# A change to a kernel

A Trainium2 kernel in Tile. Each change is traced through the code before it is run; then its result is given, and at the end why.

## The inputs

From the reference program:

~~~python
kernel_name = 'mk_conv_attn_hybrid_d2_conv_nchw128_12d5b2'
~~~

The reference program's inputs, by name, type and shape:

~~~text
x: float32 [4, 128, 64, 64]
L0_conv_ln_w: float32 [128]
L0_conv_ln_b: float32 [128]
L0_conv_lc_fc1_w: float32 [128, 1, 3, 3]
L0_conv_lc_fc1_b: float32 [128]
L0_conv_lc_ln_w: float32 [128]
L0_conv_lc_ln_b: float32 [128]
L0_conv_lc_fc2_w: float32 [128, 128]
L0_conv_lc_fc2_b: float32 [128]
L0_conv_in_proj_w: float32 [128, 32]
L0_conv_conv1d_w: float32 [64, 4]
L0_conv_conv1d_b: float32 [64]
L0_conv_x_proj_w: float32 [34, 64]
L0_conv_dt_proj_w: float32 [64, 2]
L0_conv_dt_proj_b: float32 [64]
L0_conv_A_log: float32 [64, 16]
L0_conv_D_skip: float32 [64]
L0_conv_out_proj_w: float32 [32, 64]
L0_conv_proj_w: float32 [128, 128]
L0_conv_proj_b: float32 [128]
L0_conv_skip_scale: float32 [1]
L1_attn_W_qkv: float32 [128, 384]
L1_attn_b_qkv: float32 [384]
L1_attn_W_proj: float32 [128, 128]
L1_attn_b_proj: float32 [128]
L1_ffn_router_w: float32 [128, 8]
L1_ffn_router_b: float32 [8]
L1_ffn_expert_w: float32 [8, 128, 128]
L1_ffn_expert_b: float32 [8, 128]
~~~

## The kernel

This version passes the check below. Lines that stand in the diff are not repeated here, as marked.

~~~python
from contextlib import ExitStack
import concourse.bass as bass
import concourse.tile as tile
from concourse import mybir
# ... lines 5 to 11 stand in the diff
AX = mybir.AxisListType
PSUM = bass.MemoryType.PSUM
DRAM = bass.MemoryType.DRAM
P = 128
C = 128
EPS = 1e-5
BLK = 512
NT = BLK // P
IMG = 64
ROWS = BLK // IMG
WP = IMG + 2
DI = 64
NST = 16
DH = 32
# ... lines 26 to 33 stand in the diff
    nc = tc.nc
    x, out = t["x"], t["out"]
    B, _, L = x.shape
    NB = L // BLK
    def pool(name, bufs=1, space=None):
        return ctx.enter_context(
            tc.tile_pool(name=name, bufs=bufs) if space is None
            else tc.tile_pool(name=name, bufs=bufs, space=space)
        )
    const = pool("const")
    small = pool("small", 4)
    lp = pool("lp", 2)
    ap = pool("ap", 2)
    psum = pool("psum", 2, PSUM)
    dram = pool("dram", 1, DRAM)
    def load(name, shape=None, src=None, once=False):
# ... lines 50 to 62 stand in the diff
    ones2, ones4 = (const.tile([P, P], F32R, name=f"ones{k}") for k in (2, 4))
    for o, k in ((ones2, 2), (ones4, 4)):
        nc.gpsimd.memset(o.bitcast(F32), 0.0)
        nc.gpsimd.memset(o[0:k, :].bitcast(F32), 1.0)
    nc.gpsimd.memset(ones4[0:2, :].bitcast(F32), 0.0)
    gmat = load("gmat")
    lnw, lnb, lcw, lcb = (load(k) for k in ("lnw", "lnb", "lcw", "lcb"))
    fc1b, fc2T, wconv = (load(k) for k in ("fc1b", "fc2T", "wconv"))
    inz, cb, dtb, dsk, sel = (load(k) for k in ("inz", "cb", "dtb", "dsk", "sel"))
    wbc = load("wbc")
    wout, projT = (load(k) for k in ("wout", "projT"))
    wq, wk, wv, bq, bk, wp = (load(k) for k in ("wq", "wk", "wv", "bq", "bk", "wp"))
    rw, ew = (load(k) for k in ("rw", "ew"))
    skip = load("skip", [P, 1], t["skip"].partition_broadcast(P))
    bv = load("bv", [P, C], t["bv"].partition_broadcast(P))
    rb = load("rb", [P, NE], t["rb"].partition_broadcast(P))
    def halves(hi, lo, src):
        nc.vector.tensor_copy(hi, src)
        nc.vector.tensor_sub(lo, src, hi.bitcast(F32))
    biases = const.tile([P, NE * C], F32R, name="biases")
    nc.gpsimd.memset(biases.bitcast(F32), 0.0)
    def bias_rows(name, r, at):
# ... lines 85 to 93 stand in the diff
                    out=biases[r + k : r + k + 1, at + a : at + a + m].bitcast(F32),
                    in_=hl[k].bitcast(F32),
                )
        return biases[:, at : at + n]
    eb = bias_rows("eb", 0, 0)
    fc2b, projb, bp = (bias_rows(k, 2, C * i) for i, k in enumerate(("fc2b", "projb", "bp")))
    inx = load("inx")
    cw = load("cw", once=True)
    nc.vector.tensor_mul(inx, inx, cw)
    amat = load("alog")
    nc.scalar.activation(amat, amat, AF.Exp)
# ... lines 105 to 111 stand in the diff
    nc.gpsimd.memset(zeros, 0.0)
    y0d = [dram.tile([C, WP * WP], F32, name=f"y0d{k}") for k in range(2)]
    xnd = [dram.tile([C, L + 3], F32, name=f"xnd{k}") for k in range(2)]
    for k in range(2):
        y = y0d[k].rearrange("p (r w) -> p r w", w=WP)
        for edge in (y[:, 0, :], y[:, WP - 1, :], y[:, :, 0], y[:, :, WP - 1]):
            nc.sync.dma_start(out=edge, in_=zeros)
        nc.sync.dma_start(out=xnd[k][:, 0:3], in_=zeros[:, 0:3])
    ones = const.tile([P, DH], F32, name="ones")
    nc.gpsimd.memset(ones, 1.0)
    vd = [
        [dram.tile([P, NT * NH, 2 * DH], F32, name=f"vd{k}_{i}") for i in range(NB)] for k in range(2)
    ]
    for v in vd[0] + vd[1]:
        nc.sync.dma_start(out=v[:, :, DH:], in_=ones[:, None, :].to_broadcast([P, NT * NH, DH]))
    class Ring:
        def __init__(self, tiles):
            self.tiles, self.at = tiles, 0
        def next(self):
            self.at += 1
            return self.tiles[(self.at - 1) % len(self.tiles)]
    vts = Ring([const.tile([P, NT, 2 * DH], F32, name=f"vt{k}") for k in range(11)])
    for v in vts.tiles:
        nc.gpsimd.memset(v[:, :, DH:], 1.0)
    shifts = Ring([const.tile([P, BLK], F32R, name=f"shift{k}") for k in range(2)])
# ... lines 137 to 161 stand in the diff
        for j in range(NT):
            nc.vector.bn_stats(out=st[:, j, :], in_=src[:, j, :])
        for j in range(NT):
            nc.vector.bn_aggr(out=mv[:, j, :], in_=st[:, j, :])
        rs = inv_sqrt(mv[:, :, 1], NT)
        mr = small.tile([P, NT], F32, name="mr")
        nc.vector.scalar_tensor_tensor(mr, mv[:, :, 0], -1.0, rs, ALU.mult, ALU.mult)
        for j in range(NT):
# ... lines 170 to 189 stand in the diff
            )
        n = len(lhs) - 1
# ... lines 192 to 234 stand in the diff
            nc.sync.dma_start(
# ... lines 236 to 244 stand in the diff
                nc.sync.dma_start(
                    out=c.rearrange("p r w -> p (r w)"),
                    in_=window(
                        y0D, 32 * g * WP * WP + WP * ROWS * i,
                        [[WP, 3], [WP * WP, 32], [1, ROWS * WP]],
                    ),
# ... lines 251 to 279 stand in the diff
                nc.sync.dma_start(
                    out=s, in_=window(
                        xnD, 32 * c * (L + 3) + i * BLK, [[1, 4], [L + 3, 32], [1, BLK]]
# ... lines 283 to 415 stand in the diff
                )
                d = dram.tile([NH, 2 * wide, DH, BLK], F32, name=f"{name}d", bufs=2 * NB)
                for k, a in enumerate((hi, lo)):
# ... lines 419 to 454 stand in the diff
            for kb in range(NB):
                k = ap.tile([P, BLK], F32R, name="k", bufs=9)
                nc.sync.dma_start(
                    out=k.bitcast(F32),
                    in_=m.kd[kb][h].rearrange("g d n -> (g d) n")[None].to_broadcast(
                        [2, 2 * DH, BLK]
# ... lines 461 to 467 stand in the diff
                vs.append(v)
            return ks, vs
        heads, queries, shift = {}, {}, {}
        ao = [dram.tile([P, NT, NH, DH], F32, name="aod", bufs=NB + 2) for _ in range(NB)]
        def row_max(h, qb):
            if qb == 0:
                heads[h] = stacks(h)
            q = ap.tile([P, BLK], F32R, name="q", bufs=3)
            nc.sync.dma_start(out=q.bitcast(F32), in_=m.qd[qb][h].rearrange("g d n -> (g d) n"))
            queries[h, qb] = q
# ... lines 478 to 484 stand in the diff
                    nc.vector.tensor_reduce(mx[:, j, kb : kb + 1], sc, AX.X, ALU.max)
                    yield
            neg = small.tile([P, NT], F32, name="neg")
# ... lines 488 to 494 stand in the diff
            ms = small.tile([2 * NT, P], F32, name="ms", bufs=2)
            nc.vector.tensor_copy(ms, ps[0 : 2 * NT, 0:P])
            s = shifts.next()
            nc.sync.dma_start(
                out=s[0:2, :].bitcast(F32).rearrange("a (j n) -> a j n", n=P), in_=ms
            )
            shift[h, qb] = s
# ... lines 502 to 513 stand in the diff
                )
                pT = ap.tile([P, BLK], F32, name="pT", bufs=4)
                nc.scalar.activation(pT, sc, AF.Exp, scale=ATT_SCALE)
                pTs.append((pT, vs[kb][:, j, :]))
                if k % 2:
                    for u in range(2):
                        pT, v = pTs[u]
                        nc.tensor.matmul(
                            av[64 * u : 64 * u + 64, :], lhsT=v, rhs=pT, start=k == 1, stop=k == n - 1
# ... lines 523 to 531 stand in the diff
            nc.vector.reciprocal(rden, sums[:, :, DH : DH + 1])
            ah = ap.tile([P, NT, DH], F32, name="ah", bufs=2)
            nc.vector.tensor_mul(ah, sums[:, :, 0:DH], rden.to_broadcast([P, NT, DH]))
            nc.sync.dma_start(out=ao[qb][:, :, h, :], in_=ah)
        def finished(qb):
# ... lines 537 to 555 stand in the diff
                    start=True, stop=True,
                )
            lg = routed("lg")
            nc.vector.tensor_add(
                lg, ps[:, 0 : NT * NE].rearrange("p (j e) -> p j e", e=NE),
                rb[:, None, :].to_broadcast(wide),
            )
            mx = routed("mxe", 1)
            nc.vector.tensor_reduce(mx, lg, AX.X, ALU.max)
            pr = routed("pr")
            nc.vector.tensor_sub(pr, lg, mx.to_broadcast(wide))
            nc.scalar.activation(pr, pr, AF.Exp)
            nc.vector.tensor_reduce(mx, pr, AX.X, ALU.add)
            nc.vector.reciprocal(mx, mx)
            nc.vector.tensor_mul(pr, pr, mx.to_broadcast(wide))
            revb = rev[:, None, :].to_broadcast(wide)
            def largest(src, tag):
                top, f, pick = routed(f"top{tag}", 1), routed(f"f{tag}", 1), routed(f"pick{tag}")
                nc.vector.tensor_reduce(top, src, AX.X, ALU.max)
                nc.vector.tensor_tensor(pick, src, top.to_broadcast(wide), ALU.is_equal)
                nc.vector.tensor_mul(pick, pick, revb)
                nc.vector.tensor_reduce(f, pick, AX.X, ALU.max)
                nc.vector.tensor_tensor(pick, pick, f.to_broadcast(wide), ALU.is_equal)
                return top, pick
            top1, pick1 = largest(pr, 1)
            rest = routed("rest")
            nc.vector.scalar_tensor_tensor(rest, pick1, -2.0, pr, ALU.mult, ALU.add)
            top2, pick2 = largest(rest, 2)
            nc.vector.tensor_add(pick1, pick1, pick2)
            nc.vector.tensor_mul(pr, pr, pick1)
# ... lines 586 to 596 stand in the diff
                        ex, lhsT=xf[:, j * P : (j + 1) * P], rhs=ewf[:, s], start=False, stop=True
                    )
                    for k in range(NE // 2):
                        e = NE // 2 * u + k
                        nc.vector.scalar_tensor_tensor(
# ... lines 602 to 636 stand in the diff
    c0 = {k[len("L0_conv_") :]: a for k, a in f.items() if k.startswith("L0_conv_")}
    def col(a):
        return a.reshape(-1, 1)
    def row(a):
        return a.reshape(1, -1)
    def twice(a):
        return np.concatenate([a, a])
    def zeros(*s):
        return np.zeros(s, np.float32)
    wconv = zeros(3, 32, NG, 3, 32)
    fc1 = c0["lc_fc1_w"].reshape(NG, 32, 3, 3)
    for k in range(32):
        wconv[:, k, :, :, k] = fc1[:, k].transpose(1, 0, 2)
    inx = np.concatenate([c0["in_proj_w"][:DI].T] * 4)
    inz = zeros(P, DI)
    inz[96:] = c0["in_proj_w"][DI:].T
    cw = np.repeat(c0["conv1d_w"].T, 32, axis=0)
    wout, wbc = zeros(2, DI, 2, 32), zeros(2, DI, 2, NST, 2)
    xdt, dtT = zeros(4, P), zeros(4, P)
    for c in range(2):
        d = slice(DI * c, DI * c + DI)
        wout[c, :, c] = c0["out_proj_w"].T
        wbc[c, :, c] = c0["x_proj_w"][2:].reshape(2, NST, DI).transpose(2, 1, 0)
        xdt[2 * c : 2 * c + 2, d] = c0["x_proj_w"][:2]
        dtT[2 * c : 2 * c + 2, d] = c0["dt_proj_w"].T
    alog = c0["A_log"].reshape(2, 4, 8, NST).transpose(3, 2, 1, 0).reshape(P, 4, 2)
    sel = zeros(NST, 8, 4, 32)
    for g in range(4):
        for k in range(8):
            sel[:, k, g, 8 * g + k] = 1.0
    w = f["L1_attn_W_qkv"].reshape(C, C, 3)
    bw = f["L1_attn_b_qkv"].reshape(C, 3)
    x = f["x"]
    laid = {
        "x": x.reshape(x.shape[0], C, -1),
        "gmat": np.kron(np.eye(C // 4), np.full((4, 4), 0.25)).astype(np.float32),
        "lnw": col(c0["ln_w"]), "lnb": col(c0["ln_b"]),
        "lcw": col(c0["lc_ln_w"]), "lcb": col(c0["lc_ln_b"]),
        "wconv": wconv.reshape(96, NG, 3, 32), "fc1b": col(c0["lc_fc1_b"]),
        "fc2T": c0["lc_fc2_w"].T, "fc2b": row(c0["lc_fc2_b"]),
        "inx": inx, "inz": inz, "cw": cw, "cb": col(twice(c0["conv1d_b"])),
        "xdt": xdt, "dtT": dtT, "dtb": col(twice(c0["dt_proj_b"])),
        "wbc": wbc.reshape(P, 64), "alog": alog, "sel": sel.reshape(P, 4, 32),
        "dsk": col(twice(c0["D_skip"])), "wout": wout.reshape(P, 64),
        "projT": c0["proj_w"].T, "projb": row(c0["proj_b"]), "skip": c0["skip_scale"],
        "wq": w[:, :, 0], "wk": w[:, :, 1], "wv": w[:, :, 2],
        "bq": col(bw[:, 0]), "bk": col(bw[:, 1]), "bv": bw[:, 2],
        "wp": f["L1_attn_W_proj"], "bp": row(f["L1_attn_b_proj"]),
        "rw": f["L1_ffn_router_w"], "rb": f["L1_ffn_router_b"],
        "ew": f["L1_ffn_expert_w"].transpose(1, 0, 2), "eb": row(f["L1_ffn_expert_b"]),
    }
    return {k: np.ascontiguousarray(a) for k, a in laid.items()}
def kernel(**inputs):
    import concourse.bacc as bacc
    from concourse.bass_utils import run_bass_kernel_spmd
    laid = _laid_out(inputs)
    nc = bacc.Bacc("TRN2", target_bir_lowering=False, num_devices=1)
    t = {
        k: nc.dram_tensor(f"in_{k}", a.shape, mybir.dt.from_np(a.dtype), kind="ExternalInput").ap()
        for k, a in laid.items()
    }
    t["out"] = nc.dram_tensor("out", laid["x"].shape, F32, kind="ExternalOutput").ap()
    with tile.TileContext(nc, schedule_with_timeline_sim=True) as tc:
        conv_mamba_attn_moe_kernel(tc, t)
    r = run_bass_kernel_spmd(nc, [{f"in_{k}": a for k, a in laid.items()}], core_ids=[0])
    return r.results[0]["out"].reshape(inputs["x"].shape)
~~~

## The check

Each version is built for the chip and then run in the instruction-level simulator with its race detector on. The run must end, and the outputs must be finite and agree with the reference within bounds. A version can fail by a data race, a semaphore race, a deadlock, NaN or inf, wrong values, a read of memory that it has not written, or a refusal by the build. The simulator fills memory that was never written with NaN and refuses most reads of bytes that still belong to an earlier tile. Tile gives a tile its slot at its first write; tiles of one tag take their slots in the order in which the code first writes them, while other ready work may be reordered; a deadlock over slots is found when the kernel is built.

## Change 1, to the kernel above

~~~diff
--- before.py
+++ after.py
@@ -5,7 +5,6 @@
 from concourse.masks import make_identity
 from concourse._compat import with_exitstack
 F32 = mybir.dt.float32
-I32 = mybir.dt.int32
 F32R = mybir.dt.float32r
 AF = mybir.ActivationFunctionType
 ALU = mybir.AluOpType
@@ -26,8 +25,9 @@
 NH = 4
 NE = 8
 NG = C // 32
-TMP = 9
-L0_STEPS = 520
+BANKS = {"sc1": 2, "sc2": 2, "av": 1, "y": 1, "wk": 1, "da": 1}
+L0_STEPS = 800
+LEAD = 10
 ATT_SCALE = 1.0 / (128.0**0.5)
 @with_exitstack
 def conv_mamba_attn_moe_kernel(ctx: ExitStack, tc: tile.TileContext, t: dict):
@@ -50,13 +50,15 @@
         src = t[name] if src is None else src
         shape = list(shape or src.shape)
         w = (
-            lp.tile(shape, F32, tag="tmp", name=f"w_{name}", bufs=TMP) if once
+            lp.tile(shape, F32, tag="tmpI", name=f"w_{name}", bufs=5) if once
             else const.tile(shape, F32, name=f"w_{name}")
         )
         nc.sync.dma_start(out=w, in_=src)
         return w
     ident = const.tile([P, P], F32, name="ident")
     make_identity(nc, ident)
+    mhalf = const.tile([P, NT], F32, name="mhalf")
+    nc.gpsimd.memset(mhalf, -0.5)
     rev = const.tile([P, NE], F32, name="rev")
     for e in range(NE):
         nc.gpsimd.memset(rev[:, e : e + 1], float(NE - e))
@@ -85,9 +87,9 @@
         n = t[name].shape[-1]
         for a in range(0, n, BLK):
             m = min(n - a, BLK)
-            row = lp.tile([1, BLK], F32, tag="tmp", name="row", bufs=TMP)[:, 0:m]
+            row = lp.tile([1, BLK], F32, tag="tmpI", name="row", bufs=5)[:, 0:m]
             nc.sync.dma_start(out=row, in_=t[name][:, a : a + m])
-            hl = [lp.tile([1, BLK], F32R, tag="tmp", name="hl", bufs=TMP)[:, 0:m] for _ in range(2)]
+            hl = [lp.tile([1, BLK], F32R, tag="tmpI", name="hl", bufs=5)[:, 0:m] for _ in range(2)]
             halves(*hl, row)
             for k in range(2):
                 nc.sync.dma_start(
@@ -105,7 +107,7 @@
     nc.vector.tensor_scalar_mul(amat, amat, -1.0)
     xdt, dtT = load("xdt", once=True), load("dtT", once=True)
     wdt = const.tile([P, P], F32, name="wdt")
-    pw = psum.tile([P, BLK], F32, tag="wk", name="pw")
+    pw = psum.tile([P, BLK], F32, tag="wk", name="pw", bufs=BANKS["wk"])
     nc.tensor.matmul(pw[:, 0:P], lhsT=xdt, rhs=dtT, start=True, stop=True)
     nc.vector.tensor_copy(wdt, pw[:, 0:P])
     zeros = const.tile([P, WP], F32, name="zeros")
@@ -137,25 +139,25 @@
     for s in shifts.tiles:
         nc.gpsimd.memset(s.bitcast(F32), 0.0)
     state = const.tile([P, 2, 4, 4], F32, name="state")
-    def work(name, shape=(P, BLK)):
-        return psum.tile(list(shape), F32, tag="wk", name=name)
-    def tmp(name, shape=(P, BLK), dt=F32, where=lp):
-        n = TMP if where is lp else 4
-        return where.tile(list(shape), dt, tag="tmp", name=name, bufs=n)
+    class Place:
+        def __init__(self, name, bufs, pool, bank="wk"):
+            self.name, self.bufs, self.pool, self.bank = name, bufs, pool, bank
+        def tmp(self, name, shape=(P, BLK), dt=F32):
+            return self.pool.tile(list(shape), dt, tag=f"tmp{self.name}", name=name, bufs=self.bufs)
+        def work(self, name, shape=(P, BLK)):
+            return bank(self.bank, name, shape)
+        def at(self, bank):
+            return Place(self.name, self.bufs, self.pool, bank)
+    def bank(tag, name, shape=(P, BLK)):
+        return psum.tile(list(shape), F32, tag=tag, name=name, bufs=BANKS[tag])
+    F, Lc, I, Cl = (Place(n, k, lp) for n, k in (("F", 2), ("L", 2), ("I", 5), ("C", 4)))
+    A = Place("A", 3, ap)
     def inv_sqrt(var, n):
-        v = small.tile([P, n], F32, name="v")
-        nc.vector.tensor_scalar_add(v, var, EPS)
         r = small.tile([P, n], F32, name="rs")
-        nc.vector.tensor_scalar(
-            r.bitcast(I32), v.bitcast(I32), -0.5, float(0x5F3759DF), ALU.mult, ALU.add
-        )
-        s = small.tile([P, n], F32, name="sq")
-        for _ in range(4):
-            nc.vector.tensor_mul(s, r, r)
-            nc.vector.scalar_tensor_tensor(s, s, -0.5, v, ALU.mult, ALU.mult)
-            nc.vector.scalar_tensor_tensor(r, s, 1.5, r, ALU.add, ALU.mult)
+        nc.vector.tensor_scalar_add(r, var, EPS)
+        nc.gpsimd.tensor_tensor(r, r, mhalf[:, 0:n], ALU.pow)
         return r
-    def normalised(src, where, dst=None):
+    def normalised(src, at, dst=None):
         dst = src if dst is None else dst
         st = small.tile([P, NT, 6], F32, name="st")
         mv = small.tile([P, NT, 2], F32, name="mv")
@@ -170,20 +172,21 @@
             nc.scalar.activation(
                 dst[:, j, :], src[:, j, :], AF.Identity, bias=mr[:, j : j + 1], scale=rs[:, j : j + 1]
             )
-        return transposed(dst)
-    def settled(ps, where):
-        xt = tmp("xt", (P, NT, C), where=where)
+        return transposed(dst, at)
+    def settled(ps, at):
+        xt = at.tmp("xt", (P, NT, C))
         nc.scalar.copy(xt, ps)
         return xt
-    def transposed(src):
-        ps = work("ps_t")
+    def transposed(src, at):
+        ps = at.work("ps_t")
         for j in range(NT):
             nc.tensor.transpose(ps[:, j * P : (j + 1) * P], src[:, j, :], ident)
         return ps
-    def by_token(src):
-        return transposed(src.rearrange("p (j q) -> p j q", q=P)).rearrange("p (j c) -> p j c", c=C)
-    def token_major(lhs, rhs, bias=None):
-        ps = work("ps_k", (P, NT, C))
+    def by_token(src, at):
+        ps = transposed(src.rearrange("p (j q) -> p j q", q=P), at)
+        return ps.rearrange("p (j c) -> p j c", c=C)
+    def token_major(at, lhs, rhs, bias=None):
+        ps = at.work("ps_k", (P, NT, C))
         if bias is not None:
             nc.tensor.matmul(
                 ps, lhsT=ones4, rhs=bias[:, None, :].to_broadcast([P, NT, C]), start=True, stop=False
@@ -192,43 +195,60 @@
         for j in range(NT):
             for i, (a, w) in enumerate(zip(lhs, rhs)):
                 nc.tensor.matmul(
-                    ps[:, j, :], lhsT=a(j), rhs=w, start=bias is None and i == 0,
-                    stop=i == n and (bias is None or j == NT - 1),
+                    ps[:, j, :], lhsT=a[:, j * P : (j + 1) * P], rhs=w,
+                    start=bias is None and i == 0, stop=i == n and (bias is None or j == NT - 1),
                 )
         return ps
-    def cols(a):
-        return lambda j: a[:, j * P : (j + 1) * P]
     def window(d, offset, dims):
         return bass.AP(tensor=d.tensor, offset=d.offset + offset, ap=dims)
+    def together(*streams):
+        left = [[0, n, g] for n, g in streams]
+        while left:
+            s = min(left, key=lambda s: (s[0] + 0.5) / s[1])
+            s[0] += 1
+            try:
+                next(s[2])
+            except StopIteration:
+                left.remove(s)
+                continue
+            yield
     class Image:
         pass
     def layer0(b, m):
         m.td, m.qd, m.kd = [], [], []
         y0D, xnD = y0d[b % 2], xnd[b % 2]
-        def xblk(i):
-            xb = tmp("xb")
+        y0b, res, prep, gates = {}, {}, {}, {}
+        fF, fL, fI, fC = (F.at("sc1"), Lc.at("sc2"), I, Cl.at("sc1")) if b == 0 else (F, Lc, I, Cl)
+        da_banks = ("da", "av") if b == 0 else ("da",)
+        def xblk(i, at):
+            xb = at.tmp("xb")
             nc.sync.dma_start(out=xb, in_=x[b][:, i * BLK : (i + 1) * BLK])
             return xb
-        gst = small.tile([P, NB, 6], F32, name="gst")
-        for i in range(NB):
-            nc.vector.bn_stats(out=gst[:, i, :], in_=xblk(i))
-        gmv = small.tile([P, 2], F32, name="gmv")
-        nc.vector.bn_aggr(out=gmv, in_=gst)
-        gps = work("gps")
-        nc.tensor.matmul(gps[:, 0:1], lhsT=gmat, rhs=gmv[:, 0:1], start=True, stop=True)
-        gm = small.tile([P, 1], F32, name="gm")
-        nc.vector.tensor_copy(gm, gps[:, 0:1])
-        gd = small.tile([P, 1], F32, name="gd")
-        nc.vector.tensor_sub(gd, gmv[:, 0:1], gm)
-        gv = small.tile([P, 1], F32, name="gv")
-        nc.vector.scalar_tensor_tensor(gv, gd, gd, gmv[:, 1:2], ALU.mult, ALU.add)
-        gps2 = work("gps2")
-        nc.tensor.matmul(gps2[:, 0:1], lhsT=gmat, rhs=gv, start=True, stop=True)
-        gr = inv_sqrt(gps2[:, 0:1], 1)
+        def groups():
+            gst = small.tile([P, NB, 6], F32, name="gst")
+            for i in range(NB):
+                nc.vector.bn_stats(out=gst[:, i, :], in_=xblk(i, fF))
+                yield
+            gmv = small.tile([P, 2], F32, name="gmv")
+            nc.vector.bn_aggr(out=gmv, in_=gst)
+            gps = fF.work("gps")
+            nc.tensor.matmul(gps[:, 0:1], lhsT=gmat, rhs=gmv[:, 0:1], start=True, stop=True)
+            m.gm = small.tile([P, 1], F32, name="gm")
+            nc.vector.tensor_copy(m.gm, gps[:, 0:1])
+            gd = small.tile([P, 1], F32, name="gd")
+            nc.vector.tensor_sub(gd, gmv[:, 0:1], m.gm)
+            gv = small.tile([P, 1], F32, name="gv")
+            nc.vector.scalar_tensor_tensor(gv, gd, gd, gmv[:, 1:2], ALU.mult, ALU.add)
+            gps2 = fF.work("gps2")
+            nc.tensor.matmul(gps2[:, 0:1], lhsT=gmat, rhs=gv, start=True, stop=True)
+            m.gr = inv_sqrt(gps2[:, 0:1], 1)
+            yield
         def first(i):
-            gn = xblk(i)
-            nc.vector.tensor_scalar(gn, gn, gm, gr, ALU.subtract, ALU.mult)
-            ps = normalised(settled(by_token(gn), lp), lp)
+            gn = xblk(i, fF)
+            nc.vector.tensor_scalar(gn, gn, m.gm, m.gr, ALU.subtract, ALU.mult)
+            xt = settled(by_token(gn, fF), fF)
+            yield
+            ps = normalised(xt, fF)
             y0 = lp.tile([P, BLK], F32, name="y0", bufs=3)
             nc.scalar.activation(y0, ps, AF.Identity, bias=lnb, scale=lnw)
             s = 1 + ROWS * i
@@ -236,9 +256,10 @@
                 out=y0D.rearrange("p (r w) -> p r w", w=WP)[:, s : s + ROWS, 1 : 1 + IMG],
                 in_=y0.rearrange("p (r w) -> p r w", w=IMG),
             )
-            return y0
-        def local(i, y0):
-            h = work("h", (P, ROWS, IMG))
+            y0b[i] = y0
+            yield
+        def local(i):
+            y0 = y0b.pop(i)
             cs = []
             for g in range(NG):
                 c = lp.tile([96, ROWS, WP], F32, tag="cs", name="cs", bufs=4)
@@ -251,29 +272,33 @@
                 )
                 cs.append(c)
             yield
+            h = fL.work("h", (P, ROWS, IMG))
             for dc in range(3):
                 for g in range(NG):
                     nc.tensor.matmul(
                         h[32 * g : 32 * g + 32], lhsT=wconv[:, g, dc, :],
                         rhs=cs[g][:, :, dc : dc + IMG], start=dc == 0, stop=dc == 2,
                     )
-            cm = tmp("cm")
+            cm = fL.tmp("cm")
             nc.scalar.activation(cm, h.rearrange("p r w -> p (r w)"), AF.Identity, bias=fc1b)
             yield
-            ps = normalised(settled(by_token(cm), lp), lp)
-            yield
-            g = tmp("g")
+            xt = settled(by_token(cm, fL), fL)
+            yield
+            ps = normalised(xt, fL)
+            g = fL.tmp("g")
             nc.scalar.activation(g, ps, AF.Gelu, bias=lcb, scale=lcw)
-            ps = token_major([cols(g), cols(y0)], [fc2T, ident], fc2b)
-            ps = normalised(settled(ps, lp), lp)
-            yield
-            xn = tmp("xn")
+            yield
+            xt = settled(token_major(fL, [g, y0], [fc2T, ident], fc2b), fL)
+            yield
+            ps = normalised(xt, fL)
+            xn = fL.tmp("xn")
             nc.scalar.activation(xn, ps, AF.Identity, bias=lnb, scale=lnw)
             nc.sync.dma_start(out=xnD[:, 3 + i * BLK : 3 + (i + 1) * BLK], in_=xn)
-            r = lp.tile([P, BLK], F32, name="r", bufs=3)
+            r = lp.tile([P, BLK], F32, name="r", bufs=4)
             nc.vector.scalar_tensor_tensor(r, xn, skip, y0, ALU.mult, ALU.add)
-            return r
-        def inputs(i):
+            res[i] = r
+            yield
+        def prepared(i):
             xs = []
             for c in range(4):
                 s = lp.tile([P, BLK], F32, tag="xs", name="xs", bufs=4)
@@ -283,133 +308,158 @@
                     ),
                 )
                 xs.append(s)
-            m_xin, m_zs = [], []
+            yield
+            xins, gate = [], []
             for p in range(2):
-                px = work("ps_x")
-                for c in range(2):
-                    nc.tensor.matmul(
-                        px[64 * c : 64 * c + 64], lhsT=inx, rhs=xs[2 * p + c], start=True, stop=True
-                    )
-                xin = lp.tile([P, BLK], F32, name="xin", bufs=4)
-                nc.scalar.activation(xin, px, AF.Silu, bias=cb)
-                pz = work("ps_z")
-                for c in range(2):
-                    nc.tensor.matmul(
-                        pz[64 * c : 64 * c + 64], lhsT=inz, rhs=xs[2 * p + c], start=True, stop=True
-                    )
-                zs = lp.tile([P, BLK], F32, name="zs", bufs=4)
-                nc.scalar.activation(zs, pz, AF.Silu)
-                yield
-                m_xin.append(xin)
-                m_zs.append(zs)
-            ps = work("ps_bc")
+                for w, lst, bias in ((inx, xins, cb), (inz, gate, 0.0)):
+                    ps = fI.work("ps_x")
+                    for c in range(2):
+                        nc.tensor.matmul(
+                            ps[64 * c : 64 * c + 64], lhsT=w, rhs=xs[2 * p + c], start=True, stop=True
+                        )
+                    a = lp.tile([P, BLK], F32, name="xin" if w is inx else "zs", bufs=4)
+                    nc.scalar.activation(a, ps, AF.Silu, bias=bias)
+                    lst.append(a)
+                    yield
+            ps = fI.work("ps_bc")
             for p in range(2):
                 nc.tensor.matmul(
-                    ps[64 * p : 64 * p + 64], lhsT=wbc, rhs=m_xin[p], start=True, stop=True
-                )
-            bcs = tmp("bcs")
+                    ps[64 * p : 64 * p + 64], lhsT=wbc, rhs=xins[p], start=True, stop=True
+                )
+            bcs = fI.tmp("bcs")
             nc.scalar.copy(bcs, ps)
             bcd = dram.tile([P, BLK], F32, name="bcd", bufs=3)
             nc.sync.dma_start(out=bcd, in_=bcs)
-            return m_xin, m_zs, bcd
-        def steps(xin):
-            ps = work("ps_dt")
-            nc.tensor.matmul(ps, lhsT=wdt, rhs=xin, start=True, stop=True)
-            e = tmp("e")
-            nc.scalar.activation(e, ps, AF.Abs, bias=dtb)
-            nc.scalar.activation(e, e, AF.Exp, scale=-1.0)
-            ln = tmp("ln")
-            nc.scalar.activation(ln, e, AF.Ln, bias=1.0)
-            delta = tmp("delta")
-            nc.vector.tensor_scalar(delta, ps, dtb, 0.0, ALU.add, ALU.max)
-            yield
-            lost = tmp("lost")
-            nc.vector.tensor_scalar(lost, e, 1.0, -1.0, ALU.add, ALU.add)
-            nc.gpsimd.tensor_sub(lost, e, lost)
-            nc.gpsimd.tensor_add(ln, ln, lost)
-            nc.gpsimd.tensor_add(delta, delta, ln)
-            du = tmp("du")
-            nc.gpsimd.tensor_mul(du, delta, xin)
-            res = []
-            for k, a in enumerate((delta, du)):
-                d = dram.tile([32, 4, BLK], F32, name=f"dd{k}", bufs=4)
-                nc.sync.dma_start(out=d.rearrange("r q n -> q r n"), in_=a)
-                res.append(d)
-            return res
-        def mixed(i, p, xin, zs, bcd, dd, ud):
-            y = psum.tile([P, BLK], F32, name="y", bufs=1)
-            bc = []
-            for c in range(2):
-                bc.append(lp.tile([P, 2, BLK], F32, name="bc", bufs=3))
+            yield
+            prep[i] = []
+            for p in range(2):
+                xin = xins[p]
+                ps = fI.work("ps_dt")
+                nc.tensor.matmul(ps, lhsT=wdt, rhs=xin, start=True, stop=True)
+                e = fI.tmp("e")
+                nc.scalar.activation(e, ps, AF.Abs, bias=dtb)
+                delta = fI.tmp("delta")
+                nc.vector.tensor_scalar(delta, ps, dtb, 0.0, ALU.add, ALU.max)
+                nc.scalar.activation(e, e, AF.Exp, scale=-1.0)
+                ln = fI.tmp("ln")
+                nc.scalar.activation(ln, e, AF.Ln, bias=1.0)
+                lost = fI.tmp("lost")
+                nc.vector.tensor_scalar(lost, e, 1.0, -1.0, ALU.add, ALU.add)
+                yield
+                nc.gpsimd.tensor_sub(lost, e, lost)
+                nc.gpsimd.tensor_add(ln, ln, lost)
+                nc.gpsimd.tensor_add(delta, delta, ln)
+                nc.gpsimd.tensor_mul(e, delta, xin)
+                ds = []
+                for k, a in enumerate((delta, e)):
+                    d = dram.tile([32, 4, BLK], F32, name=f"dd{k}", bufs=4)
+                    nc.sync.dma_start(out=d.rearrange("r q n -> q r n"), in_=a)
+                    ds.append(d)
+                prep[i].append((xin, gate[p], bcd, ds))
+                yield
+        def mixed(i):
+            quads = [(p, g) for p in range(2) for g in range(4)]
+            tiles, bcs, gates[i] = {}, {}, []
+            def loaded(p, g):
+                _, _, bcd, ds = prep[i][p]
+                if g == 0:
+                    bcs[p] = []
+                    for c in range(2):
+                        bc = lp.tile([P, 2, BLK], F32, name="bc", bufs=3)
+                        nc.sync.dma_start(
+                            out=bc.rearrange("p a n -> p (a n)"), in_=window(
+                                bcd, (64 * p + 32 * c) * BLK, [[2 * BLK, NST], [0, 8], [1, 2 * BLK]]
+                            ),
+                        )
+                        bcs[p].append(bc)
+                uq = lp.tile([P, 4, BLK], F32, name="uq", bufs=2)
+                dq = [lp.tile([P, 2, BLK], F32, name="dq", bufs=3) for _ in range(2)]
+                tiles[p, g] = uq, dq
+                at = 8 * g * 4 * BLK
                 nc.sync.dma_start(
-                    out=bc[c].rearrange("p a n -> p (a n)"),
-                    in_=window(
-                        bcd, (64 * p + 32 * c) * BLK, [[2 * BLK, NST], [0, 8], [1, 2 * BLK]]
-                    ),
-                )
-            for g in range(4):
-                dq = lp.tile([P, 4, BLK], F32, name="dq", bufs=2)
-                uq = lp.tile([P, 4, BLK], F32, name="uq", bufs=2)
-                for q, d in ((dq, dd), (uq, ud)):
+                    out=uq.rearrange("p q n -> p (q n)"),
+                    in_=window(ds[1], at, [[0, NST], [4 * BLK, 8], [1, 4 * BLK]]),
+                )
+                for c in range(2):
                     nc.sync.dma_start(
-                        out=q.rearrange("p q n -> p (q n)"),
-                        in_=window(d, 8 * g * 4 * BLK, [[0, NST], [4 * BLK, 8], [1, 4 * BLK]]),
+                        out=dq[c].rearrange("p q n -> p (q n)"),
+                        in_=window(
+                            ds[0], at + 2 * c * BLK, [[0, NST], [4 * BLK, 8], [1, 2 * BLK]]
+                        ),
                     )
+            def times(p, g, k):
+                uq = tiles[p, g][0]
                 for c in range(2):
                     u = uq[:, 2 * c : 2 * c + 2, :]
-                    nc.gpsimd.tensor_mul(u, u, bc[c][:, 0, None, :].to_broadcast([P, 2, BLK]))
-                    for hf in range(2):
-                        q = 2 * c + hf
-                        da = work("da")
-                        nc.scalar.activation(
-                            da, dq[:, q, :], AF.Exp, scale=amat[:, g, hf : hf + 1]
-                        )
-                        nc.vector.tensor_tensor_scan(
-                            out=uq[:, q, :], data0=da, data1=uq[:, q, :],
-                            initial=0.0 if i == 0 else state[:, p, g, q : q + 1],
-                            op0=ALU.mult, op1=ALU.add,
-                        )
-                        yield
+                    nc.gpsimd.tensor_mul(u, u, bcs[p][c][:, k, None, :].to_broadcast([P, 2, BLK]))
+            loaded(*quads[0])
+            yield
+            times(*quads[0], 0)
+            yield
+            for k, (p, g) in enumerate(quads):
+                if k + 1 < len(quads):
+                    loaded(*quads[k + 1])
+                    yield
+                    times(*quads[k + 1], 0)
+                    yield
+                uq, dq = tiles[p, g]
+                if g == 0:
+                    y = bank("y", "y")
+                for q in range(4):
+                    da = bank(da_banks[q % len(da_banks)], "da")
+                    nc.scalar.activation(
+                        da, dq[q // 2][:, q % 2, :], AF.Exp, scale=amat[:, g, q % 2 : q % 2 + 1]
+                    )
+                    nc.vector.tensor_tensor_scan(
+                        out=uq[:, q, :], data0=da, data1=uq[:, q, :],
+                        initial=0.0 if i == 0 else state[:, p, g, q : q + 1],
+                        op0=ALU.mult, op1=ALU.add,
+                    )
+                    yield
                 if i < NB - 1:
                     nc.vector.tensor_copy(state[:, p, g, :], uq[:, :, BLK - 1])
-                for c in range(2):
-                    u = uq[:, 2 * c : 2 * c + 2, :]
-                    nc.gpsimd.tensor_mul(u, u, bc[c][:, 1, None, :].to_broadcast([P, 2, BLK]))
+                times(p, g, 1)
+                yield
                 for q in range(4):
                     nc.tensor.matmul(
                         y[32 * q : 32 * q + 32], lhsT=sel[:, g, :], rhs=uq[:, q, :],
                         start=g == 0, stop=g == 3,
                     )
+                if g == 3:
+                    xin, zs, _, _ = prep[i][p]
+                    nc.vector.scalar_tensor_tensor(xin, xin, dsk, y, ALU.mult, ALU.add)
+                    nc.gpsimd.tensor_mul(zs, xin, zs)
+                    gates[i].append(zs)
                 yield
-            nc.vector.scalar_tensor_tensor(xin, xin, dsk, y, ALU.mult, ALU.add)
-            nc.gpsimd.tensor_mul(zs, xin, zs)
-            return zs
-        def closed(i, gated, r):
-            o = work("o")
+        def closed(i):
+            gated, r = gates.pop(i), res.pop(i)
+            o = fC.work("o")
             for p in range(2):
                 nc.tensor.matmul(
                     o[64 * p : 64 * p + 64], lhsT=wout, rhs=gated[p], start=True, stop=True
                 )
-            cm = tmp("cm")
+            cm = fC.tmp("cm")
             nc.vector.tensor_add(cm, o, r)
             yield
-            ps = normalised(settled(by_token(cm), lp), lp)
-            yield
-            f = tmp("f")
+            xt = settled(by_token(cm, fC), fC)
+            yield
+            ps = normalised(xt, fC)
+            f = fC.tmp("f")
             nc.scalar.activation(f, ps, AF.Identity, bias=lnb, scale=lnw)
-            xb = xblk(i)
-            ps = token_major([cols(f), cols(xb)], [projT, ident], projb)
-            tr = settled(ps, lp)
+            yield
+            xb = xblk(i, fC)
+            tr = settled(token_major(fC, [f, xb], [projT, ident], projb), fC)
             td = dram.tile([P, NT * C], F32, name="td", bufs=2 * NB)
             nc.sync.dma_start(out=td, in_=tr.rearrange("p j c -> p (j c)"))
             m.td.append(td)
-            xa = tmp("xa")
-            nc.scalar.copy(xa, normalised(tr, lp, tmp("xt", (P, NT, C))))
+            yield
+            xa = fC.tmp("xa")
+            nc.scalar.copy(xa, normalised(tr, fC, fC.tmp("xt", (P, NT, C))))
             yield
             for name, w, bias, lst, wide in (("q", wq, bq, m.qd, 2), ("k", wk, bk, m.kd, 1)):
-                ps = work(f"ps_{name}")
+                ps = fC.work(f"ps_{name}")
                 nc.tensor.matmul(ps, lhsT=w, rhs=xa, start=True, stop=True)
-                hi, lo = tmp("hi", dt=F32R), tmp("lo", dt=F32R)
+                hi, lo = fC.tmp("hi", dt=F32R), fC.tmp("lo", dt=F32R)
                 nc.scalar.activation(hi, ps, AF.Identity, bias=bias)
                 nc.vector.scalar_tensor_tensor(
                     lo, ps, bias, hi.bitcast(F32), ALU.add, ALU.subtract
@@ -419,36 +469,22 @@
                     for w_ in range(wide):
                         nc.sync.dma_start(out=d[:, wide * k + w_], in_=a.bitcast(F32))
                 lst.append(d)
-            yield
-            ps = token_major([cols(xa)], [wv])
-            vs = tmp("vs", (P, NT, C))
-            nc.vector.tensor_add(vs, ps, bv[:, None, :].to_broadcast([P, NT, C]))
+                yield
+            vs = fC.tmp("vs", (P, NT, C))
+            nc.vector.tensor_add(
+                vs, token_major(fC, [xa], [wv]), bv[:, None, :].to_broadcast([P, NT, C])
+            )
             nc.sync.dma_start(
                 out=vd[b % 2][i][:, :, 0:DH], in_=vs.rearrange("p j (h d) -> p (j h) d", d=DH)
             )
-        y0b, res, prep = {}, {}, {}
-        def prepare(i):
-            xin, zs, bcd = yield from inputs(i)
-            prep[i] = []
-            for p in range(2):
-                prep[i].append((xin[p], zs[p], bcd, *(yield from steps(xin[p]))))
-        y0b[0] = first(0)
-        yield
-        y0b[1] = first(1)
-        yield
-        res[0] = yield from local(0, y0b[0])
-        yield from prepare(0)
-        for i in range(NB):
-            if i + 2 < NB:
-                y0b[i + 2] = first(i + 2)
-                yield
-            if i + 1 < NB:
-                res[i + 1] = yield from local(i + 1, y0b[i + 1])
-                yield from prepare(i + 1)
-            gated = []
-            for p in range(2):
-                gated.append((yield from mixed(i, p, *prep[i][p])))
-            yield from closed(i, gated, res[i])
+            yield
+        yield from groups()
+        for s in range(NB + 5):
+            yield from together(*[
+                (n, f(s - k)) for k, n, f in (
+                    (0, 2, first), (2, 6, local), (3, 10, prepared), (4, 75, mixed), (5, 8, closed)
+                ) if 0 <= s - k < NB
+            ])
     def layer1(b, m):
         def stacks(h):
             ks, vs = [], []
@@ -461,7 +497,7 @@
                     ),
                 )
                 ks.append(k)
-                v = ap.tile([P, NT, 2 * DH], F32, name="v", bufs=10)
+                v = ap.tile([P, NT, 2 * DH], F32, name="v", bufs=9)
                 nc.sync.dma_start(
                     out=v, in_=vd[b % 2][kb].rearrange("p (j h) d -> p j h d", h=NH)[:, :, h, :]
                 )
@@ -478,7 +514,7 @@
             mx = small.tile([P, NT, NB], F32, name="mx")
             for kb in range(NB):
                 for j in range(NT):
-                    sc = psum.tile([P, BLK], F32, name="sc1")
+                    sc = bank("sc1", "sc1")
                     nc.tensor.matmul(
                         sc, lhsT=q[:, j * P : (j + 1) * P], rhs=heads[h][0][kb], start=True, stop=True
                     )
@@ -488,7 +524,7 @@
             nc.vector.tensor_reduce(neg, mx, AX.X, ALU.max, negate=True)
             nh = small.tile([P, 2, NT], F32R, name="nh")
             halves(nh[:, 0, :], nh[:, 1, :], neg)
-            ps = work("ps_m")
+            ps = A.work("ps_m")
             nc.tensor.transpose(
                 ps[0 : 2 * NT, 0:P], nh.bitcast(F32).rearrange("p a j -> p (a j)"), ident
             )
@@ -502,12 +538,12 @@
         def attended(h, qb):
             ks, vs = heads[h]
             q, s = queries.pop((h, qb)), shift.pop((h, qb))
-            av = psum.tile([P, BLK], F32, name="av", bufs=1)
+            av = bank("av", "av")
             n = NB * NT
             pTs = []
             for k in range(n):
                 kb, j = divmod(k, NT)
-                sc = psum.tile([P, BLK], F32, name="sc2")
+                sc = bank("sc2", "sc2")
                 nc.tensor.matmul(sc, lhsT=ones2, rhs=s, start=True, stop=False)
                 nc.tensor.matmul(
                     sc, lhsT=ks[kb][:, j * P : (j + 1) * P], rhs=q, start=False, stop=True
@@ -523,9 +559,9 @@
                         )
                     pTs = []
                 yield
-            avs = tmp("avs", where=ap)
+            avs = A.tmp("avs")
             nc.scalar.copy(avs, av)
-            ps = by_token(avs).rearrange("p j (u d) -> p j d u", u=2)
+            ps = by_token(avs, A).rearrange("p j (u d) -> p j d u", u=2)
             sums = ap.tile([P, NT, 2 * DH], F32, name="sums", bufs=2)
             nc.vector.tensor_reduce(sums, ps, AX.X, ALU.add)
             rden = small.tile([P, NT, 1], F32, name="rden")
@@ -537,19 +573,19 @@
             wide = [P, NT, NE]
             def routed(name, last=NE):
                 return small.tile([P, NT, last], F32, name=name, bufs=2)
-            aT = tmp("aT", where=ap)
-            a = tmp("a", (P, NT, C), where=ap)
+            a = A.tmp("a", (P, NT, C))
             nc.sync.dma_start(
                 out=a.rearrange("p j c -> p (j c)"), in_=ao[qb].rearrange("p j h d -> p (j h d)")
             )
-            nc.scalar.copy(aT, transposed(a))
-            ps = token_major([cols(aT)], [wp], bp)
+            aT = A.tmp("aT")
+            nc.scalar.copy(aT, transposed(a, A))
+            ps = token_major(A, [aT], [wp], bp)
             tt = ap.tile([P, NT, C], F32, name="tt", bufs=2)
             nc.sync.dma_start(out=tt.rearrange("p j c -> p (j c)"), in_=m.td[qb])
             nc.vector.tensor_add(tt, ps, tt)
-            xf = ap.tile([P, BLK], F32, name="xf", bufs=2)
-            nc.scalar.copy(xf, normalised(tt, ap, tmp("xt", (P, NT, C), where=ap)))
-            ps = work("ps_r")
+            xf = ap.tile([P, BLK], F32, name="xf", bufs=1)
+            nc.scalar.copy(xf, normalised(tt, A, A.tmp("xt", (P, NT, C))))
+            ps = A.work("ps_r")
             for j in range(NT):
                 nc.tensor.matmul(
                     ps[:, j * NE : (j + 1) * NE], lhsT=xf[:, j * P : (j + 1) * P], rhs=rw,
@@ -586,11 +622,12 @@
             nc.vector.tensor_add(top1, top1, top2)
             nc.vector.reciprocal(top1, top1)
             nc.vector.tensor_mul(pr, pr, top1.to_broadcast(wide))
+            yield
             ewf = ew.rearrange("p e c -> p (e c)")
             for j in range(NT):
                 acc = tt[:, j, :]
                 for u in range(2):
-                    ex = work("ex")
+                    ex = A.work("ex")
                     s = slice(u * BLK, (u + 1) * BLK)
                     nc.tensor.matmul(ex, lhsT=ones2, rhs=eb[:, s], start=True, stop=False)
                     nc.tensor.matmul(
@@ -602,35 +639,44 @@
                             acc, ex[:, k * C : (k + 1) * C], pr[:, j, e : e + 1], acc,
                             ALU.mult, ALU.add,
                         )
-            res = tmp("res", where=ap)
-            nc.scalar.copy(res, transposed(tt))
+                    yield
+            res = A.tmp("res")
+            nc.scalar.copy(res, transposed(tt, A))
             nc.sync.dma_start(out=out[b][:, qb * BLK : (qb + 1) * BLK], in_=res)
+            yield
         order = [(h, qb) for h in range(NH) for qb in range(NB)]
         def ahead():
             for s in order:
                 yield from row_max(*s)
         maxes = ahead()
-        for _ in range(NB * NT + 10):
+        for _ in range(NB * NT + LEAD):
             next(maxes, None)
+        tail = iter(())
         for h, qb in order:
-            for _ in attended(h, qb):
+            for k, _ in enumerate(attended(h, qb)):
                 next(maxes, None)
+                if k % 3 == 2:
+                    next(tail, None)
                 yield
+            for _ in tail:
+                pass
             if h == NH - 1:
-                finished(qb)
+                tail = finished(qb)
+        for _ in tail:
+            yield
     images = [Image() for _ in range(B)]
     for _ in layer0(0, images[0]):
         pass
     for b in range(B):
         nxt = layer0(b + 1, images[b + 1]) if b + 1 < B else iter(())
-        due = 0.0
+        due, done = 0.0, 0
         for _ in layer1(b, images[b]):
             due += L0_STEPS
             while due >= NH * NB * NB * NT:
                 due -= NH * NB * NB * NT
-                next(nxt, None)
+                done += next(nxt, 1) is None
         for _ in nxt:
-            pass
+            done += 1
 def _laid_out(i):
     import numpy as np
     f = {k: np.asarray(a) for k, a in i.items()}
~~~

### Trace

1. The diff, hunk by hunk.
   - `I32` and `TMP` go. `BANKS`, `LEAD` and `L0_STEPS = 800` arrive.
   - One-shot loads and bias rows move to tag `tmpI`, 5 slots. `mhalf` is a new constant. `pw` takes the single `wk` bank.
   - `tmp`/`work` become class `Place`: tags `tmpF` 2, `tmpL` 2, `tmpI` 5, `tmpC` 4, `tmpA` 3.
   - `inv_sqrt` becomes an add plus a GpSimd `pow`.
   - `normalised`, `transposed` and `token_major` take a place; `cols` goes.
   - `layer0` becomes five stages (`first`, `local`, `prepared`, `mixed`, `closed`) run by `together`. `r` has 4 slots, and `dq` becomes two half tiles with 3 slots.
   - `layer1`: `v` 10 to 9, `xf` 2 to 1, and `finished` becomes a generator, `tail`.

2. PSUM total: 2+2+1+1+1+1 = 8 tiles of 2 KiB, exactly the eight banks. For image 0, F and C borrow `sc1`, L borrows `sc2`, and `da` alternates with `av`. All have the same tag sizes and are emitted before `layer1(0)`. Fits.

3. SBUF in bytes per partition, with L = 4096 and NB = 8, rounding small tiles to 32 B.
   - lp: y0 6144, cs 8448, r/xs/xin/zs 32768, bc 12288, uq 16384, dq 12288, tmp 13*2048 = 26624; sum 114944.
   - ap: k 18432, v 9216, q 6144, pT 8192, sums 2048, ah 1024, tt 4096, xf 2048, tmpA 6144; sum 57344.
   - const: about 33824 (vts 11264, biases, ew and shifts 4096 each, the rest small).
   - small: about 5568.
   - The total is 211680 against about 208 KiB. The Trainium skill's SBUF page gives about 208 KiB usable. Net growth is 8192-2048-1024-2048+2048-4096-256+32 = 800. It fits by about 1,200 bytes, tightly.

4. `nc.gpsimd.tensor_tensor(r, r, mhalf[:, 0:n], ALU.pow)`: is it legal? Both inputs are SBUF fp32, so the skill's ban on GpSimd touching PSUM is kept. The PSUM source `gps2` is read by the Vector add only. `mhalf` is memset over all NT columns before use. The base is variance + 1e-5, so it is positive. The Trainium skill does not say whether this engine's pow is accepted; this stays a small risk.

5. Does one `wk` bank ever hold two live tiles in one segment?
   - `first`: `settled(by_token(gn, fF), fF)` drains before its `yield`.
   - `local`: `h` drains into `cm` before the yield.
   - `prepared`: `ps_dt` is read by Abs and by `delta` before the yield.
   - `closed`: each `ps_q`/`ps_k` is read by `hi` and `lo` before the yield.
   - `finished`: `ex` is consumed before each `yield`.
   No `wk` tile crosses a yield. Only `y` and `av` do, and each has its own bank.

6. Stage slots. From `local` on, each block advances one stage per s.
   - y0: at s, `local(s-2)` reads y0[s-2]; s-1 and s are also live. 3 slots suffice; y0[s-3] was finished in stage s-1.
   - r: written at i+2, read by the first step of `closed` at i+5; at most 4.
   - zs: `closed(s-5)` step 0 has rank 0.5/8 = 0.06; `prepared` writes its first zs at 2.5/10 = 0.25. The oldest pair is read in code before the new pair needs slots; 2+2 = 4.
   - xin: 2 held by `mixed`, 2 new; 4.
   - dd, in DRAM: two of each name per block, and two blocks are live; bcd, in DRAM too: 2 live.

7. Data order. `local(i)` reads padded rows 8i to 8i+9; the last comes from `first(i+1)`, stage i+1, before stage i+2. At i = 7 the last row is the zero edge. `prepared(i)` reads columns from i*512, of which 3+i*512 onward are written by `local(i)` one stage earlier. `mixed(i)` uses `prep[i]`, filled a stage earlier. `range(NB + 5)` reaches `closed(7)` at s = 12.

8. Temporary tags. `prepared` uses bcs, e, delta, ln, lost: 5, and the second p reuses released ones. `du` now overwrites `e`, after `lost` has read it; tracked on tiles. `closed` peaks at xa plus hi/lo plus one, 4. `local` fits its 2 slots: g is first written after xt's last read, and the next xt after g's last read. `tmpF` holds gn and xt. Fine.

9. `bc` has 3 slots, but `loaded(1,0)` runs at k = 3 while both `bcs[0]` tiles are still needed. Is that a deadlock? The second new bc waits for `times(0,3,1)`, emitted later. That needs the scans of quad 3, their `da` banks, and dq already loaded. None needs quad 4. `times(1,0,0)` is emitted before it on Pool, but the scheduler may take other ready work first, so no cycle exists.

10. `dq` likewise: the next quad's first half takes slot 3, and its second half waits for the current quad's `da` for q = 0, 1. Those exps depend only on current tiles, and the `da` tag order places current tiles first. `uq` has exactly current and next. No cycle.

11. Addresses: dq[c] begins at `at + 2 * c * BLK` and takes 2*BLK of each 4*BLK row, so q = 2c + q%2, matched by `dq[q // 2][:, q % 2, :]` and by amat's `q % 2`. Correct.

12. k and v have 9 slots each, and `stacks(h+1)` loads eight while head h is in use. With lead 42, `row_max(h+1,0)` emits `ps_m` after `attended(h,7)` k = 22. It needs k tile 7, hence the release of ks[6] after k = 27. Does the single in-order `wk` close a loop here? Steps k = 23 to 27 use sc2, av, pT and an earlier shift tile, with no `wk`. Later `wk` tiles merely wait. v tiles are not read by `row_max`. No loop.

13. `tail`: it is advanced every third step, then drained before `finished` of the next qb starts, so xf with one slot and tt with two are safe. After the last qb, `for _ in tail: yield` drains it. `ao[qb]` is complete before `finished(qb)` is created at h = 3.

14. `m.gr` sits in tag `rs` (4 slots) for the whole image. Its release follows its last reader, and the other `rs` tiles are short-lived, leaving three slots for them. No stall cycle.

15. Names: `bank` in `Place.work` resolves to the function defined before any call. `F`, `I`, `A` and `Cl` are shadowed nowhere relevant; `f` inside `closed` is local. The printed lines keep no use of `TMP`, `tmp`, `work` or `cols`.

16. Weighing: no certain fault was found. The riskiest access is the early `bc`/`dq` load into a slot whose release is emitted later. It closes because `times(p, g, 1)` and the `da` exps depend only on the current quad. Residual risks are the scheduler's handling of that look-ahead, the GpSimd pow and the margin of about 1,200 bytes. The forecast is a pass.

Verdict before the run: it passes the check (chance of passing: 80 in 100).

### Result

The version passed the check.

## Why change 1 passed

A near version produced NaN or inf:

~~~text
NonfiniteError: y0d0_210 has 2048 nan elements, 4.040404040404041%
~~~

From that version to this one:

~~~diff
--- before.py
+++ after.py
@@ -480,8 +480,8 @@
             yield
         yield from groups()
-        for s in range(NB + 4):
+        for s in range(NB + 5):
             yield from together(*[
-                (n, f(s - k)) for k, (n, f) in enumerate(
-                    ((2, first), (6, local), (10, prepared), (75, mixed), (8, closed))
+                (n, f(s - k)) for k, n, f in (
+                    (0, 2, first), (2, 6, local), (3, 10, prepared), (4, 75, mixed), (5, 8, closed)
                 ) if 0 <= s - k < NB
             ])
~~~

The riskiest place is the hand-over from `first` to `local` through `y0D`. `local(i)` reads a window of padded rows 8i to 8i+9. `first(i)` writes rows 8i+1 to 8i+8, so row 8i+9 comes from `first(i+1)`.

With `(0, 2, first), (2, 6, local)`, `first(i+1)` runs at s = i+1 and `local(i)` at s = i+2. `together` is exhausted before the next s, so the write precedes the read in code, and Tile orders the read after it. For i = 7 the row is the zero edge.

The near version's `enumerate` gave `local` offset 1, so `local(i)` ran in the same stage as `first(i+1)`. `together` picks the smallest `(s[0] + 0.5) / s[1]`: 0.5/6 for `local` against 0.5/2 for `first`. The window was therefore read before row 8i+9 was written.

The message fits: 2048 / 0.04040404 is 50688 = 96 * 528, one window. 2048 = 32 * 64 is the interior of one row over 32 channels.

The rule comes from the code and the simulator's NaN fill: Tile orders a read only after writes that precede it in code. In the kernel before the change, `first(i + 2)` stood ahead of `local(i + 1, ...)`.

The trace in hindsight. The forecast was right. Step 7 decided it: it names `first(i+1)` as the writer of the last row and puts it a stage earlier. Step 16 ranks the `bc`/`dq` look-ahead as riskiest, though the near run broke at step 7's hand-over.

Step 14 is false in "for the whole image": the last read of `m.gr` is in `first(7)` at s = 7, while s runs to 12. Its conclusion stands.

The totals of step 3 recount to 211680 bytes. The pass settles that the build and simulator accept the GpSimd `pow`, the space and the slot look-ahead. Steps 9 and 10 lean partly on the scheduler's unseen choice. None of this was run on a chip.

To carry over. When a sequential loop becomes interleaved stages, list for each stage the highest block index it reads, halo rows included, and check that the stage offsets and the interleaving rank put that write earlier in code.
